# A change to a kernel

A Trainium2 kernel in raw Bass. Each change is traced through the code before it is run; then its result is given, and at the end why.

## The inputs

From the reference program:

~~~python
kernel_name = 'mk_gnn_ffn_d1_gnn_r32_b0f516'
~~~

The reference program's inputs, by name, type and shape:

~~~text
x: float32 [3125, 256]
src: int32 [53125]
dst: int32 [53125]
L0_gnn_Wq: float32 [256, 256]
L0_gnn_bq: float32 [256]
L0_gnn_Wk: float32 [256, 256]
L0_gnn_bk: float32 [256]
L0_gnn_Wv: float32 [256, 256]
L0_gnn_bv: float32 [256]
L0_gnn_Wskip: float32 [256, 256]
L0_gnn_bskip: float32 [256]
L0_gnn_ln1_g: float32 [256]
L0_gnn_ln1_b: float32 [256]
L0_gnn_W1: float32 [256, 1024]
L0_gnn_b1: float32 [1024]
L0_gnn_W2: float32 [1024, 256]
L0_gnn_b2: float32 [256]
L0_gnn_ln2_g: float32 [256]
L0_gnn_ln2_b: float32 [256]
L0_ffn_Wr: float32 [256, 8]
L0_ffn_br: float32 [8]
L0_ffn_W1: float32 [8, 256, 256]
L0_ffn_b1: float32 [8, 256]
L0_ffn_g1: float32 [8, 256]
L0_ffn_be1: float32 [8, 256]
L0_ffn_m1: float32 [8, 256]
L0_ffn_v1: float32 [8, 256]
L0_ffn_W2: float32 [8, 256, 256]
L0_ffn_b2: float32 [8, 256]
L0_ffn_g2: float32 [8, 256]
L0_ffn_be2: float32 [8, 256]
L0_ffn_m2: float32 [8, 256]
L0_ffn_v2: float32 [8, 256]
L0_ffn_Wo: float32 [8, 256, 256]
L0_ffn_bo: float32 [8, 256]
~~~

## The kernel

This version passes the check below. Parts that the changes do not touch are left out, as marked.

~~~python
from contextlib import ExitStack
import concourse.bass as bass
from concourse import mybir
F32 = mybir.dt.float32
BF16 = mybir.dt.bfloat16
F32R = mybir.dt.float32r
I32 = mybir.dt.int32
ALU = mybir.AluOpType
ACT = mybir.ActivationFunctionType
AX = mybir.AxisListType
P = 128
N, HID, E = 3125, 256, 53125
H, D = 4, 64
FF = 4 * HID
NB, BP = 25, 128
# ... lines 16 to 18 left out
KC = HID // P
LT = 2
# ... lines 21 to 23 left out
STEPS = TILES + NB - 1
CP = 8
C = STEPS // CP
SG, SP_ = 2, STEPS // 2
W = LT * CP
CR = 4
RING = CR * CP
R = H * W
# ... lines 32 to 36 left out
PV_LAG = CP + 6
SUM_LAG = CP + 8
ADD_LAG = SUM_LAG + 1
LATE = STEPS - SUM_LAG + 1
NQ, NA, NO = 4, 2, 4
FC = FF // P
CW = 4 * BP
CH = [3, 4, 4, 4, 4, 3, 3]
NC = len(CH)
NPT = NC * FC
S_LAG = 2
NE = 8
XP = [(0, 1), (1, 4), (4, 12), (12, 20), (20, NB)]
EV = TP // 16 * 16
PARTS = [(0, REST // 16 * 16), (REST // 16 * 16, REST)]
RC = -(-REST // 8) * 8
# ... lines 53 to 58 stand in the diff
LATE_R = {2: NC - 2, 5: NC - 1}
NBA = NB - CH[-1] - CH[-2]
BIAS = NC + 2
LG_AT = [g + 2 * (g >= NC - 2) for g in range(NC)]
LG_DONE = (NC, NC + 4)
LN_EPS = 1e-5
BN_EPS = 1e-3
SCALE = float(D) ** -0.5
def held(eng, turn):
    eng.sem_inc(turn, 1)
def project(nc, ctx, io, keep):
    c = ExitStack()
    with c:
        def sb(name, shape, dt=F32):
            return c.enter_context(nc.sbuf_tensor(name, shape, dt))
        def pb(name, shape):
            return c.enter_context(nc.psum_tensor(name, shape, F32))
        def sem(name):
            return ctx.enter_context(nc.semaphore(name))
# ... lines 78 to 97 left out
        before = sb("before", [TP, TG, NB])
# ... lines 99 to 116 left out
        psKV = [pb(f"psKV{b}", [P, 512]) for b in range(3)]
        psT = [pb(f"psT{b}", [P, 512]) for b in range(2)]
        psX = [pb(f"psX{b}", [P, 512]) for b in range(3)]
# ... lines 120 to 125 left out
        s_st, s_mv, s_ve, s_rs = sem("s_st"), sem("s_mv"), sem("s_ve"), sem("s_rs")
# ... lines 127 to 132 left out
        ident, iotaF, iotaP, one = keep["ident"], keep["iotaF"], keep["iotaP"], keep["one"]
        ones = keep["ones"]
        acc, wqs, bqs, onesr = keep["acc"], keep["wqs"], keep["bqs"], keep["onesr"]
# ... lines 136 to 151 left out
        def _(sp):
# ... lines 153 to 159 left out
            def store(t):
                sp.wait_ge(s_row, t + 1)
                sp.dma_start(kv_v[:, t, :], kvst[:, t % KVB, :]).then_inc(s_kvo[t % KVB], 16)
# ... lines 163 to 167 left out
            def word_before(p0, p1):
                with nc.allow_non_contiguous_dma(reason="one word per pair of edge tiles"):
# ... lines 170 to 182 left out
            for t in range(NB):
                store(t)
# ... lines 185 to 191 left out
        def _(pool):
# ... lines 193 to 205 left out
            def roots(k):
                a, b = SGRP[k]
                pool.wait_ge(s_mv, b)
# ... lines 209 to 214 left out
            nc.gpsimd.memset(acc[:, :, HID:HALFW], 0.0)
# ... lines 216 to 232 left out
        def _(act):
# ... lines 234 to 237 left out
            def part(t):
                act.wait_ge(s_tr, t + 1)
                nc.scalar.activation(acc[:, t, 0:HID], psT[t % 2][:, 0:HID], ACT.Copy).then_inc(s_xt, 1)
            for t in range(NB):
                part(t)
                if t == 3:
                    act.dma_start(wqs[:, :, 0:HID], io["L0_gnn_Wq"].rearrange("(k p) n -> p k n", p=P)).then_inc(s_wqs, 16)
                    act.dma_start(wqs[:, :, HID:2 * HID], io["L0_gnn_Wskip"].rearrange("(k p) n -> p k n", p=P)).then_inc(s_wqs, 16)
# ... lines 246 to 251 left out
                if t == AT_PLACES:
                    act.wait_ge(s_tabpe, 3)
                    nc.scalar.activation(by_step(keep["srcI"][:, :]), as_made(psX[0], P), ACT.Copy).then_inc(s_srcI, 1)
                    nc.scalar.activation(by_step(keep["startN"][:, :]), as_made(psX[2], P), ACT.Copy).then_inc(s_srcI, 1)
                if AT_ENDS < t <= AT_ENDS + H:
# ... lines 257 to 260 left out
                    for l in range(LT):
                        nc.scalar.activation(keep["fwd"][:, :, h, 1 + l:W + 1:LT],
                                             psX[2][0:1, l * STEPS:(l + 1) * STEPS].rearrange("p (c j) -> p c j", c=C), ACT.Copy)
        @block.tensor
        def _(pe):
# ... lines 266 to 272 left out
            def products(t):
# ... lines 274 to 276 left out
                for k in range(KC):
                    last = nc.tensor.matmul(psKV[t % 3][:, :], acc[:, t, k * P:(k + 1) * P], wkv[:, k, :],
# ... lines 279 to 319 left out
        def _(dve):
# ... lines 321 to 328 left out
            def aggregate(t):
                dve.wait_ge(s_st, t + 1)
                nc.vector.bn_aggr(mv[:, t, :], st[:, t, :]).then_inc(s_mv, 1)
# ... lines 332 to 335 left out
            def norm(t):
# ... lines 337 to 341 left out
                nc.vector.tensor_scalar(xn[:, t % 4, :], xs[:, t, :], mv[:, t, 0:1], rs[:, t:t + 1],
                                        ALU.subtract, ALU.mult).then_inc(s_xn, 1)
# ... lines 344 to 377 left out
            def tiles():
# ... lines 379 to 382 left out
                nc.vector.tensor_tensor(tidx[:, :], ioGf[:, :], bs[:, :], ALU.subtract).then_inc(s_tile, 1)
                nc.vector.tensor_scalar(bm[:, :], bs[:, :], -float(BP), None, ALU.mult).then_inc(s_tile, 1)
                nc.vector.memset(n0row[:, :], NEG)
                nc.vector.memset(one[:, :], 1.0)
            def query_rows():
                dve.wait_ge(s_wqs, 32)
                for k in range(KC):
                    a = HID + k * P
                    nc.vector.tensor_tensor(wqs[:, k, a:a + P], wqs[:, k, a:a + P], ident[:, :], ALU.add)
                dve.wait_ge(s_bqs, 64)
                nc.vector.tensor_copy(bqs[:, :], bqf[:, :]).then_inc(s_const, 1)
                nc.vector.tensor_copy(onesr[:, :], ones[:, 0:1].broadcast_to([P, P]))
                dve.wait_ge(s_const, 8)
                nc.vector.tensor_tensor(bqs[32:33, :], bqf[32:33, :], bqs[32:33, :], ALU.subtract)
# ... lines 397 to 422 left out
            nxt = n0row[:, 1:LT * STEPS + 1].rearrange("p (c w) -> p c w", w=W)
            pasts = pbrow[:, :].rearrange("p (c w) -> p c w", w=W)
            def backward(h):
# ... lines 426 to 428 left out
                nc.vector.tensor_tensor(keep["bwd"][:, :, h, 1:W + 1], pasts[:, :, ::-1], nxt[:, :, ::-1], ALU.add)
# ... lines 430 to 465 left out
def attend(nc, ctx, io, keep):
    c = ExitStack()
    with c:
        def sb(name, shape, dt=F32):
            return c.enter_context(nc.sbuf_tensor(name, shape, dt))
        def pb(name, shape):
            return c.enter_context(nc.psum_tensor(name, shape, F32))
        def sem(name):
            return ctx.enter_context(nc.semaphore(name))
        ident, iotaF, iotaP, one = keep["ident"], keep["iotaF"], keep["iotaP"], keep["one"]
        q3, acc, brow = keep["q3"], keep["acc"], keep["brow"]
        wqs, bqs, onesr = keep["wqs"], keep["bqs"], keep["onesr"]
        s_kvo, s_drel = keep["s_kvo"], keep["s_drel"]
        dstR, valN = keep["dstR"], keep["valN"]
        ring = sb("ring", [P, W, CR + 1, HALFW])
        stc = sb("stc", [P, 2, H, W])
        ohT = [sb(f"ohT{b}", [BP, W * P], BF16) for b in range(2)]
        noh = sb("noh", [BP, CR])
        oh = sb("oh", [P, NO, LT, BP])
        oh0 = sb("oh0", [1, BP])
        prod = sb("prod", [P, 2, LT * HID])
        alpha = sb("alpha", [P, 2, H, W])
        alm = sb("alm", [P, H, W])
        dif = sb("dif", [P, H, W])
        nrow = sb("nrow", [R, P])
        F1 = sb("F1", [R, P])
        F2 = sb("F2", [R, P])
        B1 = sb("B1", [R, P])
        Gm = sb("Gm", [R, P])
        cin = sb("cin", [R, 1])
        bin_ = sb("bin_", [R, 1])
        carry = sb("carry", [1, H, W + 1])
        back = sb("back", [1, H, W + 1])
        iv = sb("iv", [1, H, W])
        inh = sb("inh", [1, H, W])
        fd = sb("fd", [1, H])
# ... lines 502 to 515 stand in the diff
        s_bc = [sem(f"s_bc{b}") for b in range(2)]
        s_oht, s_noh = sem("s_oht"), sem("s_noh")
        s_qe, s_prod, s_alpha = sem("s_qe"), sem("s_prod"), sem("s_alpha")
        s_mv, s_mp = sem("s_maxv"), sem("s_maxp")
        s_nrow, s_exp, s_fx, s_resc = sem("s_nrow"), sem("s_exp"), sem("s_fx"), sem("s_rescaled")
# ... lines 521 to 527 stand in the diff
        res_v = io["res"].rearrange("(t p) d -> p t d", p=BP)
        drel_row = io["drel"].rearrange("s l -> (s l)")
        block = c.enter_context(nc.Block())
# ... lines 531 to 536 stand in the diff
            return live(i, j - j % CP, fresh, CP)
        def onehot(b, k):
            if b < STEPS - NO:
                return oh[:, b % RING % NO, k, :]
            n = b - (STEPS - NO)
            return prod[:, n // 2, (n % 2) * LT * BP + k * BP:(n % 2) * LT * BP + (k + 1) * BP]
        def shared(i, j):
            return RING * i + j >= STEPS
        @block.sync
        def _(sp):
            def fetch(cc, par, fresh):
                if not fresh:
                    sp.wait_ge(s_qe, CP * (cc - 1))
                    sp.wait_ge(s_noh, cc - 1)
# ... lines 551 to 568 stand in the diff
            sp.dma_start(keep["gf"][:, :, :].rearrange("p (k q) n -> p k (q n)", k=KC),
                         io["L0_gnn_W1"].rearrange("(k p) n -> p k n", p=P)).then_inc(s_w1, 16)
            for n, a in (("g1b", "ln1_g"), ("be1", "ln1_b")):
                sp.dma_start(keep[n][:, :], io["L0_gnn_" + a].partition_broadcast(BP)).then_inc(s_row, 16)
# ... lines 573 to 579 stand in the diff
        @block.gpsimd
        def _(pool):
            def at(i, j, fresh):
                if not live(i, j, fresh):
                    return
                step = RING * i + j
                if fresh and j == 0:
                    for b in range(KVB):
                        pool.wait_ge(s_kvo[b], 16 * len(range(b, NB, KVB)))
                if not (fresh and j < CP):
                    pool.wait_ge(s_prod, step - CP + 1)
                if not (fresh and j < RING - CP):
                    pool.wait_ge(s_agg, step - (RING - CP) + 1)
                for k in range(LT):
                    nc.gpsimd.indirect_dma_start(
                        out=ring[:, LT * (j % CP) + k, j // CP:j // CP + 2, :].rearrange("p t e -> p (t e)"),
                        out_offset=None, in_=io["kv"],
                        in_offset=bass.IndirectOffsetOnAxis(ap=keep["srcI"][:, LT * step + k:LT * step + k + 1], axis=0)
                    ).then_inc(s_kv[j % CP], 16)
            walk(at)
            for b in range(LATE, STEPS):
                if b < STEPS - NO:
                    pool.wait_ge(s_agg, b - NO + 1)
                else:
                    pool.wait_ge(s_alpha, STEPS)
                for k in range(LT):
                    last = nc.gpsimd.tensor_scalar(onehot(b, k), iotaF[:, 0:BP], dstR[:, LT * b + k:LT * b + k + 1],
                                                   None, ALU.is_equal)
# ... lines 608 to 633 stand in the diff
                    if jj == 0:
                        if m == 0:
                            starts(0, 0)
                            act.wait_ge(s_mp, T_IN)
                        else:
                            act.wait_ge(s_mv, NV * (m - 1) + V_FAC)
                        nc.scalar.activation(nrow[:, 0:P], psM[0:R, P:2 * P], ACT.Copy).then_inc(s_nrow, 1)
                        if m + 1 < C:
                            starts(m + 1, (m + 1) % 2)
                    if jj == 6:
                        act.wait_ge(s_mv, NV * m + V_FMIN)
                        nc.scalar.activation(fx[:, :], fm[:, :], ACT.Exp, scale=SCALE).then_inc(s_fx, 1)
                        act.wait_ge(s_mv, NV * m + V_DIFF)
                        out = ring[:, :, (j // CP - 1) % CR, :].rearrange("p w (h e) -> p h w e", h=H)[:, :, :, D]
                        nc.scalar.activation(out, dif[:, :, :], ACT.Exp, scale=SCALE).then_inc(s_exp, 1)
                if live(i, j, fresh, PV_LAG):
                    sj = (j - PV_LAG) % RING
                    bc = CR * i + (j - PV_LAG) // CP
                    act.wait_ge(s_exp, bc + 1)
                    for k in range(LT if shared(i, j) is False else 1):
                        for h in range(H):
                            row = ring[:, LT * (sj % CP) + k, sj // CP, h * HW_:(h + 1) * HW_]
                            last = nc.scalar.activation(row[:, 0:D], row[:, 0:D], ACT.Copy, scale=row[:, D:HW_])
# ... lines 657 to 659 left out
        def _(pe):
            def expand(i, j, fresh):
                step, cc, par, jj = RING * i + j, CR * i + j // CP, j // CP % 2, j % CP
                if jj == 0:
                    pe.wait_ge(s_oht, cc + 1)
                if fresh and j < NB:
                    pe.wait_ge(s_qlo, j + 1)
# ... lines 667 to 669 left out
                for k in range(LT):
                    w = LT * jj + k
                    for part in range(3):
                        last = nc.tensor.matmul(psQ[j % NQ][:, k * HID:(k + 1) * HID], ohT[par][:, w * P:(w + 1) * P],
                                                q3[:, part, bass.ds(blk, 1), :].rearrange("p a d -> p (a d)"),
                                                start=(part == 0), stop=(part == 2))
                last.then_inc(s_qe, 1)
            def marks(m):
                pe.wait_ge(s_stc, m + 1)
                nc.tensor.transpose(psM[0:R, P:2 * P], stc[:, m % 2, :, :].rearrange("p h w -> p (h w)"), ident[:, :])
            def rest(i, j, fresh):
                m = CR * i + j // CP - 1
                jj = j % CP if staged(i, j, fresh) else None
                if live(i, j, fresh, SUM_LAG):
                    b = RING * i + j - SUM_LAG
                    sj = (j - SUM_LAG) % RING
                    pe.wait_ge(s_pv, b + 1)
                    if b >= STEPS - PV_LAG:
                        pe.wait_ge(s_pvd, b - (STEPS - PV_LAG) + 1)
                    if b < LATE:
                        pe.wait_ge(s_oh, b + 1)
# ... lines 691 to 697 stand in the diff
                        last = nc.tensor.matmul(psA[sj % NA][0:BP, 0:HALFW], onehot(b, k),
                                                ring[:, LT * (sj % CP) + k, sj // CP, :], start=(k == 0), stop=(k == LT - 1))
                    last.then_inc(s_agg, 1)
                if jj == 0:
                    pe.wait_ge(s_mv, NV * m + V_ALPHA)
                    if m == 0:
                        marks(0)
                    else:
                        pe.wait_ge(s_nrow, m + 1)
                    nc.tensor.transpose(psM[0:R, 0:P], alm[:, :, :].rearrange("p h w -> p (h w)"), ident[:, :]).then_inc(s_mp, 1)
                if jj == 1:
                    pe.wait_ge(s_mv, NV * m + V_F1)
# ... lines 710 to 723 stand in the diff
                    nc.tensor.transpose(psM[:, GM:GM + R], Gm[:, :], ident[0:R, 0:R]).then_inc(s_mp, 1)
                if jj == 6:
                    pe.wait_ge(s_mv, NV * m + V_DIFF)
# ... lines 727 to 739 stand in the diff
                if live(i, j, fresh):
                    expand(i, j, fresh)
                if fresh and QEARLY + j < NB:
                    project(QEARLY + j)
                if j > 0:
# ... lines 745 to 750 stand in the diff
            nc.vector.memset(psM[0:R, 2 * P:2 * P + 1], 0.0).then_inc(s_set, 1)
            nc.vector.memset(tails, NEG).then_inc(s_set, 1)
            nc.vector.memset(heads, NEG).then_inc(s_set, 1)
            dve.wait_ge(s_set, 3)
            def build(turn, cc, q):
                dve.wait_ge(s_bc[q % 2], 16 * turn + 16)
                nc.vector.tensor_scalar(ohT[q % 2][:, :], ohT[q % 2][:, :], iotaP[0:BP, 0:1], None, ALU.is_equal).then_inc(s_oht, 1)
                dve.wait_ge(s_oht, cc + 1)
# ... lines 759 to 768 stand in the diff
            build(0, 0, 0)
            for t in range(2, QEARLY):
                remainder(t)
                lowest(t - 1)
            def maximum(i, j, part):
                m = CR * i + j // CP - 1
                mpar = (j // CP - 1) % 2
                mv, mp = NV * m, NT * m
                at = (j % CP, part)
                def seen(n):
                    dve.wait_ge(s_mv, mv + n)
                if at == (0, 0):
                    dve.wait_ge(s_alpha, CP * m + CP)
                    nc.vector.tensor_tensor(alm[:, :, :], alpha[:, mpar, :, :],
                                            valN[:, bass.ds(W * m, W)].unsqueeze(1).broadcast_to([P, H, W]), ALU.add).then_inc(s_mv, 1)
                if at == (1, 0):
                    dve.wait_ge(s_mp, mp + T_IN)
                    dve.wait_ge(s_nrow, m + 1)
                    nc.vector.tensor_tensor_scan(out=F1[:, :], data0=nrow[:, 0:P], data1=psM[0:R, 0:P], initial=NEG,
                                                 op0=ALU.add, op1=ALU.max).then_inc(s_mv, 1)
                if at == (2, 1):
                    dve.wait_ge(s_mp, mp + T_TAIL)
                    nc.vector.tensor_tensor_scan(out=carry[:, :, :].rearrange("p h w -> p (h w)"),
                                                 data0=keep["fwd"][:, bass.ds(m, 1), :, :].rearrange("p c h w -> p (c h w)"),
                                                 data1=tails.rearrange("p h w -> p (h w)"),
                                                 initial=NEG, op0=ALU.add, op1=ALU.max).then_inc(s_mv, 1)
                if at == (2, 2):
                    seen(V_CARRY)
# ... lines 797 to 803 stand in the diff
                                                 op0=ALU.add, op1=ALU.max).then_inc(s_mv, 1)
                if at == (3, 2):
                    seen(V_F2)
                    nc.vector.tensor_tensor_scan(out=B1[:, ::-1], data0=psM[0:R, P + 1:2 * P + 1][:, ::-1], data1=F2[:, ::-1], initial=NEG,
                                                 op0=ALU.add, op1=ALU.max).then_inc(s_mv, 1)
                if at == (4, 1):
                    dve.wait_ge(s_mp, mp + T_HEAD)
                    nc.vector.tensor_tensor_scan(out=back[:, :, :].rearrange("p h w -> p (h w)")[:, ::-1],
                                                 data0=keep["bwd"][:, bass.ds(m, 1), :, :].rearrange("p c h w -> p (c h w)"),
                                                 data1=heads.rearrange("p h w -> p (h w)")[:, ::-1],
                                                 initial=NEG, op0=ALU.add, op1=ALU.max).then_inc(s_mv, 1)
                if at == (4, 2):
                    seen(V_BACK)
                    nc.vector.tensor_tensor(iv[:, :, :], back[:, :, 1:W + 1],
                                            keep["nxt"][:, bass.ds(m, 1), :].broadcast_to([1, H, W]), ALU.add).then_inc(s_mv, 1)
                    nc.vector.tensor_tensor(fd[:, :], tails[:, :, 0], back[:, :, 0], ALU.subtract).then_inc(s_mv, 1)
                if at == (5, 0):
                    seen(V_FD)
                    nc.vector.tensor_scalar(fm[:, :], fd[:, :], 0.0, None, ALU.min).then_inc(s_mv, 1)
                    nc.vector.tensor_scalar(oh0[:, :], iotaF[0:1, 0:BP], dstR[0:1, bass.ds(W * m, 1)], None,
# ... lines 824 to 830 stand in the diff
                                                 initial=bin_[:, 0:1], op0=ALU.add, op1=ALU.max).then_inc(s_mv, 1)
                if at == (6, 0):
                    dve.wait_ge(s_mp, mp + T_OUT)
                    nc.vector.tensor_tensor(dif[:, :, :], alm[:, :, :], psM[:, GM:GM + R].rearrange("p (h w) -> p h w", h=H),
                                            ALU.subtract).then_inc(s_mv, 1)
# ... lines 836 to 842 stand in the diff
                cc, q, jj = CR * i + j // CP, j // CP, j % CP
                now = staged(i, j, fresh)
                if live(i, j, fresh, ADD_LAG):
                    b = step - ADD_LAG
                    blk = nc.vector.value_load(brow[0:1, bass.ds(b, 1)], min_val=0, max_val=NB - 1)
                if live(i, j, fresh):
                    dve.wait_ge(s_kv[jj], 16 * LT * (cc + 1))
                    dve.wait_ge(s_qe, step + 1)
                    if not (fresh and j < 2):
                        dve.wait_ge(s_alpha, step - 1)
                    nc.vector.tensor_tensor(prod[:, j % 2, :].rearrange("p (k d) -> p k d", k=LT),
                                            psQ[j % NQ][:, :].rearrange("p (k d) -> p k d", k=LT),
                                            ring[:, LT * jj:LT * jj + LT, q + 1, 0:HID], ALU.mult).then_inc(s_prod, 1)
                if now:
                    maximum(i, j, 0)
                if shared(i, j) and live(i, j, fresh, PV_LAG):
                    bp = step - PV_LAG
                    sp_ = (j - PV_LAG) % RING
                    dve.wait_ge(s_exp, bp // CP + 1)
                    row = ring[:, LT * (sp_ % CP) + 1, sp_ // CP, :].rearrange("p (h e) -> p h e", h=H)
                    nc.vector.tensor_tensor(row[:, :, 0:D], row[:, :, 0:D], row[:, :, D:HW_].broadcast_to([P, H, D]),
                                            ALU.mult).then_inc(s_pvd, 1)
                if live(i, j, fresh, SUM_LAG - 1) and not shared(i, j):
                    bo = step - SUM_LAG + 1
                    sj = (j - SUM_LAG + 1) % RING
                    if not (fresh and j < SUM_LAG - 1 + NO):
                        dve.wait_ge(s_agg, bo - NO + 1)
                    nc.vector.tensor_tensor(oh[:, sj % NO, :, :], iotaF[:, 0:BP].unsqueeze(1).broadcast_to([P, LT, BP]),
                                            dstR[:, bass.ds(LT * bo, LT)].unsqueeze(2).broadcast_to([P, LT, BP]),
                                            ALU.is_equal).then_inc(s_oh, 1)
                if now:
                    maximum(i, j, 1)
                if jj == 6 and live(i, j, fresh, -CP):
                    build(2 * i + (q + 1) // 2, cc + 1, (q + 1) % CR)
                if live(i, j, fresh, ADD_LAG):
                    sj = (j - ADD_LAG) % RING
# ... lines 879 to 884 stand in the diff
                    nc.vector.tensor_tensor(row, row, psA[sj % NA][0:BP, 0:HALFW], ALU.add).then_inc(s_acc, 1)
                if now:
                    maximum(i, j, 2)
                if live(i, j, fresh):
                    dve.wait_ge(s_prod, step + 1)
                    nc.vector.tensor_reduce(alpha[:, q % 2, :, LT * jj:LT * jj + LT].rearrange("p h w -> p w h"),
                                            prod[:, j % 2, :].rearrange("p (k h d) -> p k h d", k=LT, h=H), AX.X, ALU.add
                                            ).then_inc(s_alpha, 1)
                if fresh and QEARLY + j < NB:
                    remainder(QEARLY + j)
                if fresh and QEARLY + j <= NB:
                    lowest(QEARLY + j - 1)
                if (j - ADD_LAG + 1) % CP == 0 and live(i, j, fresh, ADD_LAG - 1):
                    br = step - ADD_LAG + 1
# ... lines 899 to 906 stand in the diff
                    nc.vector.tensor_tensor(row, row, fac[:, :].unsqueeze(2).broadcast_to([BP, H, HW_]), ALU.mult).then_inc(s_resc, 1)
            walk(at)
def tail(nc, ctx, io, keep):
    c = ExitStack()
    with c:
        def sb(name, shape, dt=F32):
            return c.enter_context(nc.sbuf_tensor(name, shape, dt))
        def pb(name, shape):
            return c.enter_context(nc.psum_tensor(name, shape, F32))
        def sem(name):
            return ctx.enter_context(nc.semaphore(name))
        ident, iotaF, iotaP, acc, scT = keep["ident"], keep["iotaF"], keep["iotaP"], keep["acc"], keep["scT"]
# ... lines 919 to 941 left out
        res0 = keep["wqs"][:, :, :].rearrange("p k (t d) -> p (k t) d", d=HID)
# ... lines 943 to 958 left out
        br = sb("br", [BP, NE])
# ... lines 960 to 965 left out
        psF = [pb(f"psF{b}", [P, 512]) for b in range(4)]
        psT = pb("psT2", [P, 512])
        psO = [pb(f"psO{b}", [P, 512]) for b in range(3)]
# ... lines 969 to 977 left out
        s_mv = [sem(f"t_mv{k}") for k in range(3)]
# ... lines 979 to 982 left out
        res_v = io["res"].rearrange("(t p) d -> p t d", p=BP)
# ... lines 984 to 1002 left out
        for g in range(NC):
            T_USES += [("X", g - 2, 0), ("X", g - 2, 1)] if g >= 2 else []
            T_USES += [("T", g + 1, 0), ("T", g + 1, 1)] if g + 1 < NC else []
            T_USES += [("sc",)] if g == 1 else [("R", g - 2)] if g >= 2 else []
        for g in (NC - 2, NC - 1):
            T_USES += [("X", g, 0), ("X", g, 1), ("R", g)]
# ... lines 1009 to 1038 left out
        def _(sp):
            def residual(g):
                if g >= 2:
                    sp.wait_ge(s_yr, g)
                sp.dma_start(res[:, 0:size(g), :], res_v[:, blocks(g), :]).then_inc(s_res, 16)
# ... lines 1044 to 1069 left out
            sp.dma_start(br[:, :], io["L0_ffn_br"].partition_broadcast(BP)).then_inc(s_wr, 16)
# ... lines 1071 to 1082 left out
            for g in range(NC):
                sp.wait_ge(s_ob, o_at["L3", NJ - NC + g, len(banks(g)) - 1] + 1)
                full = size(g) - (1 if g == NC - 1 else 0)
                sp.dma_start(out_f[:, first(g):first(g) + full, :], acc[:, first(g):first(g) + full, 0:HID]).then_inc(s_out, 16)
                if g == NC - 1:
                    for a, b in PARTS:
                        sp.dma_start(out_r[a:b, :], acc[a:b, NB - 1, 0:HID]).then_inc(s_out, 16)
            sp.wait_ge(s_out, 16 * NC + 16 * len(PARTS))
        @block.gpsimd
        def _(pool):
# ... lines 1093 to 1096 left out
            def columns(kind, g, k):
                n = tx_at[kind, g, k]
                pool.wait_ge(s_th, n + 1)
                high = hTh[:, g % 2, k, 0:cols(g)] if kind == "T" else xh[:, k, tokens(g)]
                low = hTl[:, g % 2, k, 0:cols(g)] if kind == "T" else xl[:, k, tokens(g)]
                nc.gpsimd.tensor_tensor(low, tf[:, n % 2, 0:cols(g)], high, ALU.subtract).then_inc(s_tl, 1)
            def gelu_low(p):
                g = p // FC
                pool.wait_ge(s_ev, p + 1)
                nc.gpsimd.tensor_tensor(gTl[:, p % 4, 0:cols(g)], gf[:, p % 4, 0:cols(g)], gTh[:, p % 4, 0:cols(g)],
                                        ALU.subtract).then_inc(s_gl, 1)
            def hidden_low(layer, i, m):
# ... lines 1109 to 1111 left out
                high, low = (h1h, h1l) if layer == 1 else (h2h, h2l)
                nc.gpsimd.tensor_tensor(low[:, i % 2, m, 0:w], gf[:, n % 4, 0:w], high[:, i % 2, m, 0:w], ALU.subtract
                                        ).then_inc(s_gl, 1)
            def weight_low(e, l):
                n = 4 + 3 * e + l
                pool.wait_ge(s_wh, 8 + 3 * e + l + 1)
                nc.gpsimd.tensor_tensor(half(e, l, 1), we[:, n % 4, :].rearrange("p (k n) -> p k n", k=KC), half(e, l, 0),
                                        ALU.subtract).then_inc(s_wl, 1)
# ... lines 1120 to 1159 left out
        def _(act):
            def columns(kind, g, k):
# ... lines 1162 to 1165 left out
                nc.scalar.activation(tf[:, n % 2, 0:cols(g)], psT[:, 0:cols(g)], ACT.Copy)
                high = hTh[:, g % 2, k, 0:cols(g)] if kind == "T" else xh[:, k, tokens(g)]
                nc.scalar.activation(high, psT[:, 0:cols(g)], ACT.Copy).then_inc(s_th, 1)
            def plain(g):
# ... lines 1170 to 1172 left out
                for u in range(size(g)):
                    last = nc.scalar.activation(xn2[:, u, :], acc[:, first(g) + u, 0:HID], ACT.Identity, bias=nm[:, u:u + 1],
# ... lines 1175 to 1201 left out
            def weight_high(e, l):
                n = 4 + 3 * e + l
                act.wait_ge(s_we[n % 4], 16 * (n // 4 + 1))
                nc.scalar.activation(half(e, l, 0), we[:, n % 4, :].rearrange("p (k n) -> p k n", k=KC), ACT.Copy).then_inc(s_wh, 1)
# ... lines 1206 to 1208 left out
            def w1_high(q):
                nc.scalar.activation(w1h[:, q // 2, (q % 2) * CW:(q % 2 + 1) * CW], gf[:, q, :], ACT.Copy).then_inc(s_wh, 1)
# ... lines 1211 to 1215 left out
            for q in range(4):
                act.wait_ge(s_we[q], 16)
                nc.scalar.activation(w2h[:, 2 * q:2 * q + 2, :], we[:, q, :].rearrange("p (m n) -> p m n", m=2), ACT.Copy).then_inc(s_wh, 1)
# ... lines 1219 to 1252 left out
        def _(pe):
# ... lines 1254 to 1270 left out
            def columns(kind, g, k):
                bank_free((kind, g, k))
                pe.wait_ge(s_h if kind == "T" else s_xn, g + 1)
                src = acc[:, blocks(g), :] if kind == "T" else xn2
# ... lines 1275 to 1277 left out
            def router(g):
                bank_free(("R", g))
# ... lines 1280 to 1432 left out
        def _(dve):
            def rows(t, n):
                return t[:, :].unsqueeze(1).broadcast_to([BP, n, HID])
            def x1(t):
                return acc[:, t, 0:HID]
            def values(g):
# ... lines 1439 to 1441 left out
                nc.vector.tensor_tensor(
                    y[:, 0:n, :].rearrange("p t (h d) -> p (t h) d", h=H),
                    acc[:, blocks(g), :].rearrange("p t (h e) -> p (t h) e", h=H)[:, :, 0:D],
# ... lines 1445 to 1456 left out
                last.then_inc(s_mv[0], 1)
                dve.wait_ge(s_mv[0], g + 1)
# ... lines 1459 to 1461 left out
                for u in range(n):
                    last = nc.vector.scalar_tensor_tensor(out=y[:, u, :], in0=y[:, u, :], scalar=mv[:, 0, u, 0:1], in1=g1b[:, :],
                                                          op0=ALU.subtract, op1=ALU.mult)
# ... lines 1465 to 1479 left out
                    nc.vector.tensor_tensor(x1(slice(t, t + w)), psO[o_at["S", g, b] % 3][:, 0:w * HID].rearrange("p (u d) -> p u d", u=w),
                                            x1(slice(t, t + w)), ALU.add).then_inc(s_ob, 1)
            def second_stats(g):
# ... lines 1483 to 1490 left out
                last.then_inc(s_mv[1], 1)
                dve.wait_ge(s_mv[1], g + 1)
# ... lines 1493 to 1495 left out
                for u in range(n):
                    last = nc.vector.scalar_tensor_tensor(out=x1(t + u), in0=x1(t + u), scalar=mv[:, 1, u, 0:1], in1=g2b[:, :],
                                                          op0=ALU.subtract, op1=ALU.mult)
# ... lines 1499 to 1501 left out
            def second_norm(g):
# ... lines 1503 to 1517 left out
                last.then_inc(s_mv[2], 1)
                dve.wait_ge(s_mv[2], g + 1)
# ... lines 1520 to 1527 left out
            def logits(g):
                n = size(g)
                got = psT[:, 0:2 * NE * n].rearrange("p (u e) -> p u e", u=n)
                dve.wait_ge(s_pt, t_at["R", g] + 1)
                nc.vector.tensor_tensor(lg[:, blocks(g), :], got[:, :, 0:NE], br[:, :].unsqueeze(1).broadcast_to([BP, n, NE]),
# ... lines 1533 to 1535 left out
            def softmax_in(part, a, b):
                g = (NC - 3, NC - 1)[part]
                dve.wait_ge(s_pd, td_at["R", g] + 1)
                nc.vector.tensor_reduce(mx[:, a:b], lg[:, a:b, :], AX.X, ALU.max).then_inc(s_lg, 1)
                dve.wait_ge(s_lg, LG_DONE[part] - 1)
                nc.vector.tensor_tensor(lg[:, a:b, :], lg[:, a:b, :], mx[:, a:b].unsqueeze(2).broadcast_to([BP, b - a, NE]),
                                        ALU.subtract).then_inc(s_lg, 1)
# ... lines 1543 to 1550 left out
            def high(layer, i):
                w = cols(i % NC)
                for m in range(KC):
                    n = f_at[f"L{layer}", i, m]
                    dve.wait_ge(s_ev, n + 1)
                    nc.vector.tensor_copy((h1h if layer == 1 else h2h)[:, i % 2, m, 0:w], gf[:, n % 4, 0:w]).then_inc(s_dh, 1)
# ... lines 1557 to 1579 left out
            def across(g):
# ... lines 1581 to 1584 left out
                nc.vector.tensor_tensor(wTl[:, g % 2, 0:w], psT[0:NE, 0:w], wTh[:, g % 2, 0:w], ALU.subtract).then_inc(s_pd, 1)
            def denominators(a, b, done):
                ends = acc[:, a:b, :].rearrange("p t (h e) -> p t h e", h=H)[:, :, :, D]
# ... lines 1588 to 1594 left out
            for a, q in enumerate((0, 2, 1, 3)):
                at = slice(q % 2 * CW, (q % 2 + 1) * CW)
                dve.wait_ge(s_wh, a + 1)
                nc.vector.tensor_tensor(w1l[:, q // 2, at], gf[:, q, :], w1h[:, q // 2, at], ALU.subtract).then_inc(s_wd, 1)
# ... lines 1599 to 1604 left out
            nc.vector.tensor_tensor(b2f[:, :], b2f[:, :], b2a[:, :], ALU.subtract).then_inc(s_b2, 1)
# ... lines 1606 to 1613 left out
            for q in range(4):
                dve.wait_ge(s_wh, 5 + q)
                nc.vector.tensor_tensor(w2l[:, 2 * q:2 * q + 2, :], we[:, q, :].rearrange("p (m n) -> p m n", m=2),
                                        w2h[:, 2 * q:2 * q + 2, :], ALU.subtract).then_inc(s_wd, 1)
            for g in range(NC):
# ... lines 1619 to 1631 left out
                if g == 1:
                    dve.wait_ge(s_prm, 128)
                    dve.wait_ge(s_hvl, 16)
                    for l in range(2):
                        nc.vector.tensor_tensor(sc[:, 2 * l, :], prm[:, 4 * l + 1, :], hv[:, l, :], ALU.mult).then_inc(s_sc, 1)
                        nc.vector.tensor_tensor(tmp[:, l, :], prm[:, 4 * l, :], prm[:, 4 * l + 3, :], ALU.subtract).then_inc(s_sc, 1)
# ... lines 1638 to 1647 left out
                    nc.vector.tensor_tensor(wrs[:, :, NE:2 * NE], wr[:, :, :], wrs[:, :, 0:NE], ALU.subtract).then_inc(s_wrs, 1)
                    nc.vector.tensor_tensor(bol[:, :], bo[:, :], boh[:, :], ALU.subtract).then_inc(s_wrs, 1)
# ... lines 1650 to 1655 left out
            high(1, 0)
            summed(NC - 1)
            for i in range(NJ + 1):
                if i + 1 < NJ:
                    high(1, i + 1)
                if i < NJ:
                    high(2, i)
# ... lines 1663 to 1682 left out
def build(nc, io):
    io = dict(io)
    io["kv"] = nc.dram_tensor("kv_rows", [NPAD, KVW], F32, kind="Internal").ap()
    io["roots"] = nc.dram_tensor("variance_roots", [2, NE * HID], F32, kind="Internal").ap()
    io["res"] = nc.dram_tensor("residual", [NPAD, HID], F32, kind="Internal").ap()
    io["rec"] = nc.dram_tensor("tile_records", [TILES, 3 * TL], F32, kind="Internal").ap()
    io["drel"] = nc.dram_tensor("step_destinations", [STEPS, TL], BF16, kind="Internal").ap()
    with ExitStack() as ctx:
        keep = {}
        def sb(stack, name, shape, dt=F32):
            keep[name] = stack.enter_context(nc.sbuf_tensor("k_" + name, shape, dt))
# ... lines 1694 to 1696 left out
        sb(ctx, "one", [1, 1])
# ... lines 1698 to 1706 left out
        with ExitStack() as summed:
            sb(summed, "acc", [BP, NB, HALFW])
            with ExitStack() as graph:
                sb(graph, "q3", [BP, 3, NB, HID], BF16)
                sb(graph, "wqs", [P, KC, 2 * HID])
                sb(graph, "bqs", [P, 2 * HID], F32R)
                sb(graph, "onesr", [P, P], F32R)
# ... lines 1714 to 1717 left out
                for n in ("fwd", "bwd"):
                    sb(graph, n, [1, C, H, W + 1], BF16)
                sb(graph, "nxt", [1, C, W], BF16)
# ... lines 1721 to 1723 left out
_INS = ["x", "src", "dst"] + ["L0_gnn_" + n for n in (
    "Wq", "bq", "Wk", "bk", "Wv", "bv", "Wskip", "bskip", "ln1_g", "ln1_b", "W1", "b1", "W2", "b2", "ln2_g", "ln2_b")] + [
    "L0_ffn_" + n for n in ("Wr", "br", "W1", "b1", "g1", "be1", "m1", "v1", "W2", "b2", "g2", "be2", "m2", "v2", "Wo", "bo")]
def kernel(**inputs):
# ... lines 1728 to 1733 left out
    for name in _INS:
        a = _np.ascontiguousarray(inputs[name])
        arrays[f"in_{name}"] = a
        io[name] = nc.dram_tensor(f"in_{name}", a.shape, _mybir.dt.from_np(a.dtype), kind="ExternalInput").ap()
    io["out"] = nc.dram_tensor("out_0", (N, HID), _mybir.dt.float32, kind="ExternalOutput").ap()
# ... lines 1739 to 1741 left out
~~~

## The check

Each version is built for the chip and then run in the instruction-level simulator with its race detector on. The run must end, and the outputs must be finite and agree with the reference within bounds. A version can fail by a data race, a semaphore race, a deadlock, NaN or inf, wrong values, a read of memory that it has not written, or a refusal by the build. The simulator fills memory that was never written with NaN and refuses most reads of bytes that still belong to an earlier tile.

## Change 1, to the kernel above

~~~diff
--- before.py
+++ after.py
@@ -53,6 +53,7 @@
 SGRP = [(0, 1), (1, 4), (4, 8), (8, 12), (12, 16), (16, 20), (20, NB)]
 KVB = 4
 QEARLY = 9
+SKIP = 12
 NP = 2 * NE
 NJ = NE * NC
 LATE_X = {(0, 0): (NC - 2, 0), (0, 1): (NC - 2, 1), (3, 1): (NC - 1, 0), (4, 0): (NC - 1, 1)}
@@ -502,14 +503,15 @@
         fm = sb("fm", [1, H])
         fx = sb("fx", [1, H])
         fac = sb("fac", [BP, H])
-        qst = sb("qst", [BP, 2, 2 * HID])
+        qrem = sb("qrem", [BP, 2, HID])
+        skst = sb("skst", [BP, 2, HID])
         psQ = [pb(f"psQ{b}", [P, 512]) for b in range(NQ)]
         psA = [pb(f"psA{b}", [P, 512]) for b in range(NA)]
         psM = pb("psM", [P, 512])
-        psR = pb("psR", [P, 512])
-        tails = psR[0:1, 0:H * (W + 1)].rearrange("p (h w) -> p h w", h=H)
-        heads = psR[0:1, 256:256 + H * (W + 1)].rearrange("p (h w) -> p h w", h=H)
-        GM = 264
+        psS = pb("psS", [P, 512])
+        GM, TAILS, CIN, FAC, HEADS, BIN = 264, 328, 396, 400, 404, 472
+        tails = psM[0:1, TAILS:TAILS + H * (W + 1)].rearrange("p (h w) -> p h w", h=H)
+        heads = psM[0:1, HEADS:HEADS + H * (W + 1)].rearrange("p (h w) -> p h w", h=H)
         s_set = sem("s_set")
         s_stc = sem("s_stc")
         s_kv = [sem(f"s_kv{k}") for k in range(CP)]
@@ -521,7 +523,7 @@
         s_pvd = sem("s_pv_dve")
         s_pv, s_oh, s_ohp, s_agg, s_acc = sem("s_pv"), sem("s_oh"), sem("s_oh_pool"), sem("s_agg"), sem("s_acc")
         s_qp, s_qhi, s_qr1, s_qmid, s_qlo = sem("s_qp"), sem("s_qhi"), sem("s_qr1"), sem("s_qmid"), sem("s_qlo")
-        s_qres, s_zero = sem("s_qres"), sem("s_zero")
+        s_sk, s_skout, s_zero = sem("s_skip"), sem("s_skip_out"), sem("s_zero")
         s_reso = [sem(f"s_reso{b}") for b in range(2)]
         s_w1, s_row, s_hvd, s_res = sem("t_w1"), sem("t_row"), sem("t_hvd"), sem("t_res")
         keep.update(s_w1=s_w1, s_row=s_row, s_hvd=s_hvd, s_res=s_res)
@@ -531,6 +533,10 @@
         def walk(at):
             for place in range(STEPS + ADD_LAG):
                 at(place // RING, place % RING, place < RING)
+        def query(t):
+            return psA[t % NA][:, t // NA % 2 * HID:(t // NA % 2 + 1) * HID]
+        def skipped(t):
+            return psS[:, t % 2 * HID:(t % 2 + 1) * HID]
         def live(i, j, fresh, lag=0):
             return 0 <= RING * i + j - lag < STEPS
         def staged(i, j, fresh):
@@ -551,18 +557,17 @@
                 sp.dma_start(ohT[par][:, :], drel_row[bass.ds(cc * (W * P), W * P)].partition_broadcast(BP)
                              ).then_inc(s_bc[par], 16)
             def store(t):
-                sp.wait_ge(s_qres, t + 1)
-                sp.dma_start(res_v[:, t, :], qst[:, t % 2, HID:2 * HID]).then_inc(s_reso[t % 2], 16)
+                sp.wait_ge(s_skout, t + 1)
+                sp.dma_start(res_v[:, t, :], skst[:, t % 2, :]).then_inc(s_reso[t % 2], 16)
             sp.wait_ge(s_drel, 16)
             fetch(0, 0, True)
             fetch(1, 1, True)
-            for t in range(QEARLY + CP):
+            for t in range(NB):
+                if t + SKIP + 1 >= 2 * CP and (t + SKIP + 1) % CP == 0 or t == 0:
+                    cc = max(2, (t + SKIP + 1) // CP + 1)
+                    fetch(cc, cc % 2, False)
                 store(t)
-            fetch(2, 0, False)
-            for t in range(QEARLY + CP, NB):
-                store(t)
-            fetch(3, 1, False)
-            sp.wait_ge(s_qp, NB)
+            sp.wait_ge(s_sk, NB)
             for b in range(2):
                 sp.wait_ge(s_reso[b], 16 * len(range(b, NB, 2)))
             sp.dma_start(wqs[:, :, :].rearrange("p k (t d) -> p (k t) d", d=HID)[:, 0:CH[0], :], res_v[:, 0:CH[0], :]).then_inc(s_res, 16)
@@ -573,7 +578,7 @@
             sp.dma_start(keep["b2f"][0:2, :], io["L0_gnn_b2"].partition_broadcast(2)).then_inc(s_row, 16)
             sp.dma_start(keep["b1r"][:, :], io["L0_gnn_b1"].rearrange("(c p) -> c p", p=P)).then_inc(s_row, 16)
             sp.dma_start(io["roots"].rearrange("l (q b) -> q l b", b=16), keep["vf"][:, :, :]).then_inc(s_hvd, 16)
-            for cc in range(CR, C):
+            for cc in range((NB - 1 + SKIP + 1) // CP + 2, C):
                 fetch(cc, cc % 2, False)
             for b in range(2):
                 sp.wait_ge(s_reso[b], 16 * len(range(b, NB, 2)))
@@ -608,26 +613,33 @@
                 last.then_inc(s_ohp, 1)
         @block.scalar
         def _(act):
-            def project_out(t):
+            def high(t):
                 act.wait_ge(s_qp, t + 1)
+                nc.scalar.activation(q3[:, 0, t, :], query(t), ACT.Copy).then_inc(s_qhi, 1)
+            def middle(t):
+                act.wait_ge(s_qr1, t + 1)
+                nc.scalar.activation(q3[:, 1, t, :], qrem[:, t % 2, :], ACT.Copy).then_inc(s_qmid, 1)
+            def skip_out(t):
+                act.wait_ge(s_sk, t + 1)
                 if t >= 2:
-                    act.wait_ge(s_qlo, t - 1)
                     act.wait_ge(s_reso[t % 2], 16 * (t // 2))
-                nc.scalar.activation(qst[:, t % 2, :], psA[t % NA][:, :], ACT.Copy).then_inc(s_qres, 1)
-                act.wait_ge(s_qres, t + 1)
-                nc.scalar.activation(q3[:, 0, t, :], qst[:, t % 2, 0:HID], ACT.Copy).then_inc(s_qhi, 1)
+                nc.scalar.activation(skst[:, t % 2, :], skipped(t), ACT.Copy).then_inc(s_skout, 1)
                 nc.scalar.activation(acc[:, t, 0:HID].rearrange("p (k n) -> p k n", k=KC),
                                      iotaF[:, :].unsqueeze(1).broadcast_to([P, KC, P]), ACT.Copy, scale=0.0).then_inc(s_zero, 1)
-                act.wait_ge(s_qr1, t + 1)
-                nc.scalar.activation(q3[:, 1, t, :], qst[:, t % 2, 0:HID], ACT.Copy).then_inc(s_qmid, 1)
             def starts(m, par):
                 nc.scalar.activation(stc[:, par, :, :], keep["startN"][:, bass.ds(W * m, W)].unsqueeze(1).broadcast_to([P, H, W]),
                                      ACT.Copy).then_inc(s_stc, 1)
             for t in range(QEARLY):
-                project_out(t)
+                high(t)
+                if t:
+                    middle(t - 1)
             def at(i, j, fresh):
                 if fresh and QEARLY + j < NB:
-                    project_out(QEARLY + j)
+                    high(QEARLY + j)
+                if fresh and QEARLY + j <= NB:
+                    middle(QEARLY + j - 1)
+                if 0 <= RING * i + j - SKIP - 1 < NB:
+                    skip_out(RING * i + j - SKIP - 1)
                 m = CR * i + j // CP - 1
                 jj = j % CP
                 if staged(i, j, fresh):
@@ -691,7 +703,7 @@
                     else:
                         pe.wait_ge(s_ohp, b - LATE + 1)
                     if fresh and j == SUM_LAG:
-                        pe.wait_ge(s_qres, NB)
+                        pe.wait_ge(s_qr1, NB)
                     if not (fresh and j < SUM_LAG + NA):
                         pe.wait_ge(s_acc, b - NA + 1)
                     for k in range(LT):
@@ -710,14 +722,14 @@
                     nc.tensor.matmul(tails[:, :, 1:W + 1], F1[:, P - 1:P], ident[0:R, 0:R], start=True, stop=True).then_inc(s_mp, 1)
                 if jj == 2:
                     pe.wait_ge(s_mv, NV * m + V_INH)
-                    nc.tensor.matmul(psR[0:R, 128:129], inh[:, :, :].rearrange("p h w -> p (h w)"), one[0:1, 0:1],
+                    nc.tensor.matmul(psM[0:R, CIN:CIN + 1], inh[:, :, :].rearrange("p h w -> p (h w)"), one[0:1, 0:1],
                                      start=True, stop=True).then_inc(s_mp, 1)
                 if jj == 3:
                     pe.wait_ge(s_mv, NV * m + V_B1)
                     nc.tensor.matmul(heads[:, :, 0:W], B1[:, 0:1], ident[0:R, 0:R], start=True, stop=True).then_inc(s_mp, 1)
                 if jj == 4:
                     pe.wait_ge(s_mv, NV * m + V_FD)
-                    nc.tensor.matmul(psR[0:R, 384:385], iv[:, :, :].rearrange("p h w -> p (h w)"), one[0:1, 0:1],
+                    nc.tensor.matmul(psM[0:R, BIN:BIN + 1], iv[:, :, :].rearrange("p h w -> p (h w)"), one[0:1, 0:1],
                                      start=True, stop=True).then_inc(s_mp, 1)
                 if jj == 5:
                     pe.wait_ge(s_mv, NV * m + V_G)
@@ -727,13 +739,19 @@
                     if m + 1 < C:
                         marks(m + 1)
                     pe.wait_ge(s_fx, m + 1)
-                    nc.tensor.matmul(psM[0:BP, 400:400 + H], oh0[:, :], fx[:, :], start=True, stop=True).then_inc(s_mp, 1)
+                    nc.tensor.matmul(psM[0:BP, FAC:FAC + H], oh0[:, :], fx[:, :], start=True, stop=True).then_inc(s_mp, 1)
             def project(t):
-                if t >= NA:
-                    pe.wait_ge(s_qres, t - NA + 1)
+                if t >= 2 * NA:
+                    pe.wait_ge(s_qr1, t - 2 * NA + 1)
                 for k in range(KC):
-                    nc.tensor.matmul(psA[t % NA][:, :], acc[:, t, k * P:(k + 1) * P], wqs[:, k, :], start=(k == 0), stop=False)
-                nc.tensor.matmul(psA[t % NA][:, :], onesr[:, :], bqs[:, :], start=False, stop=True).then_inc(s_qp, 1)
+                    nc.tensor.matmul(query(t), acc[:, t, k * P:(k + 1) * P], wqs[:, k, 0:HID], start=(k == 0), stop=False)
+                nc.tensor.matmul(query(t), onesr[:, :], bqs[:, 0:HID], start=False, stop=True).then_inc(s_qp, 1)
+            def skip(t):
+                if t >= 2:
+                    pe.wait_ge(s_skout, t - 1)
+                for k in range(KC):
+                    nc.tensor.matmul(skipped(t), acc[:, t, k * P:(k + 1) * P], wqs[:, k, HID:2 * HID], start=(k == 0), stop=False)
+                nc.tensor.matmul(skipped(t), onesr[:, :], bqs[:, HID:2 * HID], start=False, stop=True).then_inc(s_sk, 1)
             for t in range(QEARLY):
                 project(t)
             def at(i, j, fresh):
@@ -745,6 +763,8 @@
                     rest(i, j - 1, fresh)
                 elif not fresh:
                     rest(i - 1, RING - 1, False)
+                if 0 <= RING * i + j - SKIP < NB:
+                    skip(RING * i + j - SKIP)
             walk(at)
         @block.vector
         def _(dve):
@@ -759,10 +779,12 @@
                 nc.vector.tensor_scalar(noh[:, q:q + 1], ohT[q % 2][:, 0:1], -1.0, 1.0, ALU.mult, ALU.add).then_inc(s_noh, 1)
             def remainder(t):
                 dve.wait_ge(s_qhi, t + 1)
-                nc.vector.tensor_tensor(qst[:, t % 2, 0:HID], qst[:, t % 2, 0:HID], q3[:, 0, t, :], ALU.subtract).then_inc(s_qr1, 1)
+                if t >= 2:
+                    dve.wait_ge(s_qlo, t - 1)
+                nc.vector.tensor_tensor(qrem[:, t % 2, :], query(t), q3[:, 0, t, :], ALU.subtract).then_inc(s_qr1, 1)
             def lowest(t):
                 dve.wait_ge(s_qmid, t + 1)
-                nc.vector.tensor_tensor(q3[:, 2, t, :], qst[:, t % 2, 0:HID], q3[:, 1, t, :], ALU.subtract).then_inc(s_qlo, 1)
+                nc.vector.tensor_tensor(q3[:, 2, t, :], qrem[:, t % 2, :], q3[:, 1, t, :], ALU.subtract).then_inc(s_qlo, 1)
             remainder(0)
             remainder(1)
             lowest(0)
@@ -797,7 +819,7 @@
                     nc.vector.tensor_copy(inh[:, :, :], carry[:, :, 0:W]).then_inc(s_mv, 1)
                 if at == (3, 0):
                     dve.wait_ge(s_mp, mp + T_CARRY)
-                    nc.vector.tensor_copy(cin[:, :], psR[0:R, 128:129]).then_inc(s_mv, 1)
+                    nc.vector.tensor_copy(cin[:, :], psM[0:R, CIN:CIN + 1]).then_inc(s_mv, 1)
                 if at == (3, 1):
                     seen(V_CIN)
                     nc.vector.tensor_tensor_scan(out=F2[:, :], data0=nrow[:, 0:P], data1=psM[0:R, 0:P], initial=cin[:, 0:1],
@@ -824,7 +846,7 @@
                                             ALU.is_equal).then_inc(s_mv, 1)
                     dve.wait_ge(s_mp, mp + T_IV)
                     nc.vector.tensor_copy(tails[:, :, 0], carry[:, :, W]).then_inc(s_mv, 1)
-                    nc.vector.tensor_copy(bin_[:, :], psR[0:R, 384:385]).then_inc(s_mv, 1)
+                    nc.vector.tensor_copy(bin_[:, :], psM[0:R, BIN:BIN + 1]).then_inc(s_mv, 1)
                 if at == (5, 1):
                     seen(V_BIN)
                     nc.vector.tensor_tensor_scan(out=Gm[:, ::-1], data0=psM[0:R, P + 1:2 * P + 1][:, ::-1], data1=F2[:, ::-1],
@@ -836,7 +858,7 @@
                 if at == (7, 0):
                     dve.wait_ge(s_mp, mp + T_FAC)
                     at_noh = (j // CP - 1) % CR
-                    nc.vector.tensor_scalar(fac[:, :], psM[0:BP, 400:400 + H], noh[:, at_noh:at_noh + 1], None,
+                    nc.vector.tensor_scalar(fac[:, :], psM[0:BP, FAC:FAC + H], noh[:, at_noh:at_noh + 1], None,
                                             ALU.add).then_inc(s_mv, 1)
             def at(i, j, fresh):
                 step = RING * i + j
@@ -879,6 +901,8 @@
                     dve.wait_ge(s_agg, b + 1)
                     if not (fresh and j < ADD_LAG + 1):
                         dve.wait_ge(s_acc, b)
+                    if b < NB:
+                        dve.wait_ge(s_zero, b + 1)
                     if sj % CP == 0:
                         dve.wait_ge(s_resc, CR * i + (j - ADD_LAG) // CP + 1)
                     row = acc[:, bass.ds(blk, 1), :].rearrange("p a d -> p (a d)")
@@ -899,8 +923,8 @@
                     m = CR * i + (j - ADD_LAG + 1) // CP
                     blk = nc.vector.value_load(brow[0:1, bass.ds(br, 1)], min_val=0, max_val=NB - 1)
                     dve.wait_ge(s_mv, NV * m + V_FAC)
-                    if fresh and j < ADD_LAG:
-                        dve.wait_ge(s_zero, NB)
+                    if br < NB:
+                        dve.wait_ge(s_zero, br + 1)
                     if not (fresh and j < ADD_LAG):
                         dve.wait_ge(s_acc, br)
                     row = acc[:, bass.ds(blk, 1), :].rearrange("p a (h e) -> p (a h) e", h=H)
~~~

### Trace

1. The diff in order.
- `SKIP = 12` is new.
- `qst` (2 x 512 fp32) becomes `qrem` and `skst` (2 x 256 each). Bank `psR` becomes `psS`. The tails, heads, carry-in and boundary cells move into `psM` at 328, 404, 396 and 472.
- `s_qres` is replaced by `s_sk` and `s_skout`.
- `query(t)` and `skipped(t)` pick half banks of `psA` and `psS`.
- The SP stores and fetches are interleaved, and the final fetch range changes.
- ACT gets `high`, `middle` and `skip_out`.
- PE gets a new wait in `rest`, moved matmul targets, a narrower `project`, and `skip`.
- DVE reads `query(t)` directly, reads the moved cells, and waits for `s_zero` per block.

2. Space. `qst` held 2·512·4 = 4096 bytes; `qrem` plus `skst` hold 2·256·4·2 = 4096. PSUM is 4 `psQ` + 2 `psA` + `psM` + `psS` = 8 banks, as before. No refusal comes from space.

3. `psM` layout. With H=4 and W=16, R=64. Columns: alm 0–127, marks 128–255, zero column 256, Gm 264–327, tails 328–395, CIN 396, FAC 400–403, heads 404–471, BIN 472. All are disjoint and below 512. Each matmul there is a single start/stop one, and the Trainium skill's PSUM page says `first_mm` clears bits and not data, so the NEG cells and `tails[:, :, 0]` survive.

4. Do the moved cells create a bank conflict in `psM`? For one m:
- The tails matmul waits `V_F1`, and the F1 scan has waited `s_nrow`.
- The DVE carry scan waits `T_TAIL`.
- The CIN matmul waits `V_INH`; its copy waits `T_CARRY`.
- The F2 and B1 scans read before `V_B1`, for which the heads matmul waits.
- `fd` reads tails before `V_FD`, for which the BIN matmul waits.
- The tails and `bin_` copies follow `T_IV`, and PE writes Gm only after `V_G`.
- `dif` reads after `T_OUT`; marks(m+1) and FAC come after `V_DIFF`.
- ACT reads the next marks into nrow after `V_FAC`, and PE waits `s_nrow` before the next alm transpose.

PE, DVE and ACT therefore alternate in this bank. That last PE wait protects no common byte (0–127 against 128–255); it keeps the bank exclusive. This area closes.

5. SP order. STEPS is 232 if TILES is 208 (53125 edges over 256). At t=0, `fetch(2)` waits for `s_qe` 8. The condition `(t + 13) % 8 == 0` with t+13 ≥ 16 gives t=3, 11, 19 and cc=3, 4, 5. The later range starts at 37//8 + 2 = 6, so no chunk is skipped or doubled. `fetch(3)` needs `s_qe` 16, given at place 15. skip(2) runs at place 14 and ACT's skip_out(2) at 15, so the stores ahead do not depend on it. `skip_out(5)`, at place 18, needs store(3), which follows `fetch(3)` and is free by then. No cycle.

6. Query chain order. DVE: remainder(0), remainder(1), lowest(0), remainder(2) waiting `s_qlo` 1. ACT: high(0), high(1), middle(0), high(2), middle(1). Remainder(2) needs high(2) and lowest(0), and both precede it. In a middle trip at place 5, ACT runs high(14) and middle(13), and DVE runs remainder(14) after lowest(12). Last trip: high(24) at place 15, middle(24) at place 16, lowest(24) at place 16. `qrem[t % 2]` is rewritten only after `s_qlo` t-1, which covers lowest(t-2); middle(t-2) came before that lowest. This closes.

7. Accumulator zeroing. skip(t) is PE's last read of `acc[:, t]`. ACT waits `s_sk` t+1 and then zeroes. The add for b sits at place b+17 and waits `s_zero` b+1, while skip_out(b) sits at b+13. After b=24 all 25 are zeroed. For b < 25 the block must be at most b, which holds if steps visit blocks in order; the `brow` construction is left out.

8. `psA` halves. `query(t)` uses bank t % 2 and half t//2 % 2:
- t=0: bank 0, columns 0–255
- t=1: bank 1, columns 0–255
- t=2: bank 0, columns 256–511
- t=3: bank 1, columns 256–511
- t=4: bank 0, columns 0–255

Question: what keeps PE out of bank 0 while tile 0 is being read? PE issues the first nine with `for t in range(QEARLY): project(t)`, and the guard is `if t >= 2 * NA: pe.wait_ge(s_qr1, t - 2 * NA + 1)`. For t=2 and t=3 the guard is not taken. After project(0) increments `s_qp` to 1, ACT's high(0) reads `psA[0][:, 0:256]`. PE goes through project(1) and then project(2), writing `psA[0][:, 256:512]` over all 128 partitions. Nothing in project(2) waits for `s_qhi` or `s_qr1`.

9. Can another wait order them? PE's path from project(0) to project(2) consists only of matmuls on `acc`, `wqs`, `onesr` and `bqs`. Remainder(0) on DVE also reads `psA[0]` after `s_qhi` 1, again with no link to project(2). For t=4 the wait is `s_qr1` ≥ 1, which releases only tile 0; high(2) and remainder(2), reading the other half of bank 0, are still unordered with project(4). The same pattern continues to t=24, where the wait is 21 while tile 22 may still be read. The former guard, `s_qres` ≥ t-1, covered tile t-2, the bank's previous occupant.

10. Does disjointness of columns excuse it? The Trainium skill's PSUM page says a TensorE write and a ScalarE or VectorE read in one bank and one 32-partition quadrant collide even at disjoint columns, and it asks for ordering by bank and quadrant. Here all four quadrants are shared. Byte overwriting itself is excluded by the t-3 guard, so only the bank is exposed.

11. ACT against DVE in `psA`: high(2) waits only for `s_qp` 3 in program order after middle(0), which waits `s_qr1` 1. So remainder(0) precedes high(2). That pair closes; the PE pairs do not.

12. `psS`. Both halves share one bank. skip(1) has no wait, so it may write columns 256–511 while skip_out(0) reads 0–255. For t ≥ 2 the wait `s_skout` ≥ t-1 covers tile t-2, not t-1. skip(1) is a place later than skip(0), with expand and rest waits between. None shown in that short path clearly waits for ACT's copy of tile 0. It is the same kind of fault, later in the run.

13. Aggregation's first use of `psA` comes after `pe.wait_ge(s_qr1, NB)`, when the last readers of the queries are done. This closes.

14. Weighing. Byte-level hazards, counts and deadlock all close. The first exposed access is project(2) writing bank `psA[0]` while high(0) or remainder(0) reads it, with no wait of any kind. It occurs right at the start of the attention phase, before the `psS` case. Values would likely be right if only bytes were compared, which leaves some chance of a pass. The forecast is a PSUM bank conflict.

Verdict before the run: it fails with a data race (chance of passing: 23 in 100).

### Result

The version failed with a data race.

~~~text
PsumBankConflict: PSUM bank conflict (core 0): Activation READ(psA0) and the earlier PE WRITE(psA0) both use PSUM bank 4, partitions 0-31, and nothing orders them: the earlier instruction is PE instruction #138 and engine Activation is only synchronized with PE instructions through #132.
Prior Instruction I-5284 :  PE Matmult out=[dt.float32@psA0_set+256:[[512, 128], [1, 256]]] in=[dt.float32r@k_bqs_set:[[512, 128], [1, 256]], dt.float32r@k_onesr_set:[[128, 128], [1, 128]]] start_tensor_calc=False stop_tensor_calc=True tile_size=(128, 128) tile_position=(0, 0)  update:S[s_qp]++1
Current Instruction I-2842 : ACT Activation wait:S[s_qp]>=1 out=[dt.bfloat16@k_q3_set:[[19200, 128], [1, 256]]] in=[dt.float32@psA0_set:[[512, 128], [1, 256]], 0, 1, 0] func=ActivationFunctionType.Copy  update:S[s_qhi]++1
~~~

## Trying a fix

Steps 8 and 9 found this: PE #138 is the bias matmul of project(2), writing `psA0` at +256, while high(0), waiting only `s_qp>=1` (PE through #132), reads `psA0`. Step 12's `psS` slip needs the same order: wait for the bank's previous tile.

~~~diff
--- before.py
+++ after.py
@@ -742,12 +742,12 @@
                     nc.tensor.matmul(psM[0:BP, FAC:FAC + H], oh0[:, :], fx[:, :], start=True, stop=True).then_inc(s_mp, 1)
             def project(t):
-                if t >= 2 * NA:
-                    pe.wait_ge(s_qr1, t - 2 * NA + 1)
+                if t >= NA:
+                    pe.wait_ge(s_qr1, t - NA + 1)
                 for k in range(KC):
                     nc.tensor.matmul(query(t), acc[:, t, k * P:(k + 1) * P], wqs[:, k, 0:HID], start=(k == 0), stop=False)
                 nc.tensor.matmul(query(t), onesr[:, :], bqs[:, 0:HID], start=False, stop=True).then_inc(s_qp, 1)
             def skip(t):
-                if t >= 2:
-                    pe.wait_ge(s_skout, t - 1)
+                if t >= 1:
+                    pe.wait_ge(s_skout, t)
                 for k in range(KC):
                     nc.tensor.matmul(skipped(t), acc[:, t, k * P:(k + 1) * P], wqs[:, k, HID:2 * HID], start=(k == 0), stop=False)
~~~

project(t) now follows remainder(t-2), itself after high(t-2); skip(t) follows skip_out(t-1). Both banks become exclusive without new space. The new risk is a wait cycle, but remainder(7+j) belongs to DVE place j-2, and skip_out(t-1) opens ACT place t+12, whose needs precede skip(t) in PE order. A second fault hidden in the moved `psM` cells or left-out lines remains possible, though the recount finds none, so a pass is likely. Chance of passing: 83 in 100.

The patched version passed the check.

The run confirms that both new waits pass together, without a deadlock; neither was run alone, nor was the patched version on a chip. The patch cures the fault. It gives up PE filling one half of a bank while the other is read: PE's lead falls from four query tiles to two, and from two skip tiles to one. "`remainder(7+j)` belongs to DVE place j-2" holds only from j = 2; `remainder(7)` and `remainder(8)` run before `walk(at)`. `skip_out(t-1)` opens ACT place t+12 only from t = 5; up to t = 4 `middle`, and up to t = 3 also `high`, comes before it there, and what they need also precedes skip(t) in PE order. The banks made exclusive are three, not two: `psA[0]`, `psA[1]` and `psS`.

## Why change 1 failed

Exclusion in PSUM goes by bank and quadrant, even for disjoint columns; the rule is in the message and in the Trainium skill's PSUM page. Before the change, query and skip shared one full-bank tile, and `pe.wait_ge(s_qres, t - NA + 1)` let PE reuse the bank only after ACT had copied all of it.

A chip would be exposed too: that page measures `PSUM_COLLISION` and wrong read data for overlapping accesses. This kernel on a chip was not run.

The trace in hindsight. Step 8 decided it, and step 10 supplied the bank rule. The result confirms the pair on ACT. The exposure to `remainder(0)` and the later tiles follows from the code but is not named by the message. The `psS` fault of step 12 was not reached; the patched version does not have it, since `skip(1)` there waits for `s_skout` 1. The patched version also supports the closures on `psM`, the SP fetches and `s_zero` in simulation. Step 7 rested on the left-out `brow` construction, and the 232 steps of step 5 on a left-out `TILES`, derived from the edge count.

To carry over. When a PSUM bank is split into column halves to double-buffer between PE and a reading engine, check that each PE write is ordered against that engine's reads of both halves in the quadrants it writes, including the first trips where the guard is skipped, and not just of its own half.
